# A change to a kernel

A Trainium2 kernel in raw Bass. Each change is traced through the code before it is run; then its result is given, and at the end why.

## The inputs

From the reference program:

~~~python
kernel_name = 'mk_xattn_ffn_d2_seqx_r4_5a370c'
~~~

The reference program's inputs, by name, type and shape:

~~~text
x: float32 [32, 128, 256]
ctx_1024: float32 [32, 128, 256]
mask_BxS_bk1: bool [32, 128]
L0_ffn_w12: float32 [8, 1024, 256]
L0_ffn_w3: float32 [8, 256, 512]
L0_ffn_gate_w: float32 [8, 256]
L1_ffn_w1: float32 [1024, 256]
L1_ffn_b1: float32 [1024]
L1_ffn_w2: float32 [256, 1024]
L1_ffn_b2: float32 [256]
~~~

## The kernel

This version passes the check below. Parts that the changes do not touch are left out, as marked.

~~~python
from contextlib import ExitStack
import concourse.bass as bass
from concourse import mybir
ALU = mybir.AluOpType
ACT = mybir.ActivationFunctionType
DT = mybir.dt
F32, F32R, F16, BF16 = DT.float32, DT.float32r, DT.float16, DT.bfloat16
I32, U32, U8 = DT.int32, DT.uint32, DT.uint8
AX_X = mybir.AxisListType.X
P = 128
T = 32
D = 256
DC = D // P
E = 8
H = 512
HC = H // P
F = 1024
FC = F // P
Q = 4
NQ = T // Q
R = 2 * Q
# ... lines 22 to 30 left out
RMS_EPS = 1e-6
QUANT_EPS = 1e-5
# ... lines 33 to 40 left out
def after(eng, sem, count):
    if not (isinstance(count, int) and count <= 0):
        eng.wait_ge(sem, count)
# ... lines 44 to 52 left out
    def post(self, ins):
        ins.then_inc(self.sem, 1)
        self.n += 1
    def join(self):
        self.eng.wait_ge(self.sem, self.start + self.n)
# ... lines 58 to 60 left out
def advance(sequence, n):
    for _ in range(n):
        next(sequence, None)
# ... lines 64 to 75 left out
        chain.post(dve.scalar_tensor_tensor(out=u, in0=u, scalar=-0.5, in1=v, op0=ALU.mult, op1=ALU.mult))
        yield
        chain.join()
        chain.post(dve.scalar_tensor_tensor(out=y, in0=u, scalar=1.5, in1=y, op0=ALU.add, op1=ALU.mult))
        yield
RSQRT_N = 11
# ... lines 82 to 92 left out
    chain.post(dve.scalar_tensor_tensor(out=var, in0=a, scalar=0.25, in1=var, op0=ALU.mult, op1=ALU.add))
    yield
MOMENTS_N = 7
NORM_N = MOMENTS_N + 1 + RSQRT_N
# ... lines 97 to 101 left out
def build(nc, x, c_rows, c_turned, mask, w12, w3, gate, w1, b1, w2, b2, out):
    z_rows = nc.dram_tensor("z_rows", (Z_ROWS, 2 * D), F16, kind="Internal").ap()
    y_rows = nc.dram_tensor("expert_rows", (NB * P, D), F32, kind="Internal").ap()
    whole = ExitStack()
    with whole:
# ... lines 107 to 110 left out
        PS = whole.enter_context(nc.psum_tensor("banks", [P, 8, 512], F32))
        X1 = sbw("x_rows", [P, T, D], F32)
        ident = sbw("ident", [P, P], F32)
        ident16 = sbw("ident16", [P, P], F16)
# ... lines 115 to 121 left out
        W12 = sbm("w12_parts", [P, E, 2, DC, 2 * H], F16)
# ... lines 123 to 140 left out
def attend0(nc, sem, PS, X1, ident, ident16, rowmask, place, prob, W12, W3H, W3L, w12_raw, wsc, blk_exp, blk_row,
            blk_inv, z_rows, xd, ctd, gate, mask, w12, w3):
    st = ExitStack()
    with st:
        def sb(name, shape, dt=F32):
            return st.enter_context(nc.sbuf_tensor(name, shape, dt))
        ones = sb("ones", [P, P])
        ones16 = sb("ones16", [P, P], F16)
        lower16 = sb("lower16", [P, P], F16)
# ... lines 150 to 163 left out
        zp = sb("z_parts", [P, ZP, 2 * D], F16)
# ... lines 165 to 167 left out
        ss = sb("square_sums", [P, 2 * E])
# ... lines 169 to 173 left out
        first = sb("first", [P, T, E], F16)
        second = sb("second", [P, T, E], F16)
        both = sb("both", [P, T, E], F16)
        a1 = sb("route_work1", [P, 8, E])
        a2 = sb("route_work2", [P, 8, E])
# ... lines 179 to 183 left out
        over, hot, hot2, be, br, dl, e2, r2, n_e, nblk, bend, shift = (
# ... lines 185 to 189 left out
        zeros = cT[:, 0, :].bitcast(F16)
# ... lines 191 to 205 left out
        squared, totalled, scaled = sem("w12_squared"), sem("w12_totalled"), sem("w12_scaled")
# ... lines 207 to 238 left out
        with nc.Block() as block:
# ... lines 240 to 311 left out
            def _(act):
                a = nc.scalar
                def square(n):
                    e, half = divmod(n, 2)
                    act.wait_ge(w12_in[e], 16)
                    cols = slice(half * 2 * H, (half + 1) * 2 * H)
                    a.activation(W3H[:, e, :, :].rearrange("p c d -> p (c d)").bitcast(BF16)[:, cols], raw12(e)[:, cols],
                                 ACT.Square, accum_out=ss[:, n:n + 1]).then_inc(squared, 1)
                def high_w12():
                    act.wait_ge(scaled, SCALE)
                    a.activation(part12(0, 0), raw12(0), ACT.Copy, scale=wsc[:, 0:1]).then_inc(w_high, 1)
# ... lines 323 to 335 left out
                def high_z(t):
                    after(act, scattered[t % ZP], 32 * (t // ZP))
                    act.wait_ge(z_made, t + 1)
                    a.activation(zp[:, t % ZP, 0:D], z[:, t % 2, :], ACT.Copy).then_inc(zh_made, 1)
                def keep_zt(t):
                    after(act, lg_made, t - 1)
                    act.wait_ge(zt_made, t + 1)
                    a.activation(zT[:, t % 2, :], PS[:, 4 + t % 2, 0:D], ACT.Copy).then_inc(zt_kept, 1)
# ... lines 344 to 358 left out
            def _(pe):
# ... lines 360 to 405 left out
                for s in range(STEPS):
# ... lines 407 to 414 left out
                    if s == T + 2:
                        pe.wait_ge(sm_made, T)
                        pe.wait_ge(squared, 2 * E)
                        pe.matmul(PS[:, 0, 0:2 * E], ones[:, :], ss[:, :], start=True, stop=True).then_inc(totalled, 1)
# ... lines 419 to 421 left out
            def _(dve):
# ... lines 423 to 492 left out
                def scale():
                    ch = Chain(dve, scaled, 0)
                    dve.wait_ge(totalled, 1)
                    sums = PS[:, 0, 0:2 * E].rearrange("p (e two) -> p e two", two=2)
                    ch.link(v.tensor_reduce(tot[:, :], sums, AX_X, ALU.add))
# ... lines 498 to 521 left out
                def choose(r):
# ... lines 523 to 529 left out
                    def pick(logits, top, code, one_hot):
                        ch.join()
                        ch.post(v.tensor_reduce(top[:, tt], logits, AX_X, ALU.max))
                        yield
                        ch.join()
                        ch.post(v.tensor_tensor(a1[:, 0:n, :], logits, over_e(top), ALU.is_equal))
                        yield
                        ch.join()
                        ch.post(v.tensor_tensor(a1[:, 0:n, :], a1[:, 0:n, :], rev, ALU.mult))
                        yield
                        ch.join()
                        ch.post(v.tensor_reduce(code[:, tt], a1[:, 0:n, :], AX_X, ALU.max))
# ... lines 542 to 550 left out
                    ch.post(v.scalar_tensor_tensor(out=a2[:, 0:n, :], in0=first[:, tt, :], scalar=-HUGE,
                                                   in1=LG[:, 0:n, :], op0=ALU.mult, op1=ALU.add))
                    yield
                    yield from pick(a2[:, 0:n, :], m2, c2, second)
# ... lines 555 to 557 left out
                def put_down(r):
# ... lines 559 to 566 left out
                    for k, hot_k in enumerate((first, second)):
                        ch.link(v.tensor_tensor(a4[:, 0:n, :], hot_k[:, tt, :], a3[:, 0:n, :], ALU.mult))
                        ch.link(v.tensor_reduce(pos[:, tt, k], a4[:, 0:n, :], AX_X, ALU.add))
                    ch.link(v.tensor_copy(put_at[:, tt, :], pos[:, tt, :]))
                    assert ch.n == PUT
                def block_tables():
# ... lines 573 to 578 left out
                    ch.link(v.tensor_reduce(nblk, over, AX_X, ALU.add))
# ... lines 580 to 586 left out
                    ch.link(v.tensor_reduce(be, hot[:, :, 0:E], AX_X, ALU.add))
                    ch.post(v.tensor_scalar(blk_exp[:, :], be, float(E - 1), None, ALU.min))
                    ch.link(v.tensor_tensor(hot, exp_e[:, :].unsqueeze(1).broadcast_to([P, NB, E + 1]),
                                            be.unsqueeze(2).broadcast_to([P, NB, E + 1]), ALU.is_equal))
                    ch.link(v.tensor_tensor(hot2, hot, shift.unsqueeze(1).broadcast_to([P, NB, E + 1]), ALU.mult))
                    ch.link(v.tensor_reduce(br, hot2, AX_X, ALU.add))
# ... lines 593 to 596 left out
                    ch.link(v.tensor_reduce(blk_inv[:, :], hot2[:, :, 0:E], AX_X, ALU.add))
                    for k, hot_k in enumerate((first, second)):
                        ch.link(v.tensor_tensor(moved, hot_k[:, :, :], shift[:, 0:E].unsqueeze(1).broadcast_to([P, T, E]),
                                                ALU.mult))
                        ch.link(v.tensor_reduce(gone, moved, AX_X, ALU.add))
                        ch.link(v.tensor_tensor(place[:, :, k], pos[:, :, k], gone, ALU.subtract))
                    dve.wait_ge(exped, 1)
                    ch.link(v.tensor_scalar(r2, e2, 1.0, None, ALU.add))
                    ch.link(v.reciprocal(prob[:, 0, :], r2))
# ... lines 606 to 618 left out
                advance(norms(0), NORM)
                dve.wait_ge(made, 10)
                norm_links = choice_links = iter(())
                for s in range(STEPS):
# ... lines 623 to 630 left out
                    advance(norm_links, 3)
                    advance(choice_links, 3)
                    for t in range(*x_stat_step.get(s, (0, 0))):
                        x_moments(t)
                    advance(norm_links, 2)
                    if 1 <= s <= T:
                        add_product(s - 1)
                    advance(norm_links, 2)
                    advance(choice_links, 3)
                    if s - 1 in z_tile:
                        low_z(z_tile[s - 1])
                    advance(norm_links, 2)
                    advance(choice_links, 2)
                    if 2 <= s <= T + 1:
                        x1_moments(s - 2)
                    advance(norm_links, NORM)
                    if s - 4 in last_z:
                        advance(choice_links, PICK)
# ... lines 649 to 660 left out
def experts(nc, sem, PS, W12, W3H, W3L, w12_raw, wsc, blk_inv, blk_exp, blk_row, z_rows, y_rows):
    st = ExitStack()
    with st:
        def sb(name, shape, dt=F32):
            return st.enter_context(nc.sbuf_tensor(name, shape, dt))
        zT = sb("z_turned", [P, ZB, 2 * DC, P], F16)
        win = sb("w12_of_block", [P, 2, 2, DC, 2 * H], F16)
# ... lines 668 to 683 left out
        with nc.Block() as block:
# ... lines 685 to 705 left out
            def _(pool):
                def prepare(e):
# ... lines 708 to 710 left out
                    for n in range(4):
                        cols = slice(n * H, (n + 1) * H)
                        ch.link(pool.tensor_scalar(raw[:, cols], raw[:, cols], wsc[:, e:e + 1], None, ALU.mult))
                        ch.link(pool.tensor_copy(high[:, cols], raw[:, cols]))
                        ch.link(pool.tensor_tensor(low[:, cols], raw[:, cols], high[:, cols], ALU.subtract))
# ... lines 716 to 725 left out
            def _(pe):
# ... lines 727 to 745 left out
                def down(j, u, e):
                    pe.wait_ge(gl_made, j + 1)
                    after(pe, ye_made, j - 1)
                    n = 0
                    for c in range(HC):
                        for gg, w in ((gh, W3L), (gh, W3H), (gl, W3H)):
                            mm = pe.matmul(PS[:, 6 + u, 0:D], gg[:, u, c * P:(c + 1) * P],
                                           w[:, e, c, :].rearrange("p a d -> p (a d)"),
                                           start=(n == 0), stop=(n == 3 * HC - 1))
                            n += 1
                            if n == 3 * HC - 2:
                                may_go_up(j + 2)
                    mm.then_inc(y_made, 1)
# ... lines 759 to 761 left out
                for j in range(NB):
# ... lines 763 to 767 left out
                    down(j, u, e[j % READ])
            @block.scalar
            def _(act):
# ... lines 771 to 776 left out
                def round_g(j, u):
                    after(act, y_made, j - 1)
                    act.wait_ge(g_made, j + 1)
                    a.activation(gh[:, u, :], g[:, :], ACT.Copy).then_inc(gh_made, 1)
                def keep_y(j, u):
                    after(act, ye_out[u], 8 * (j - u))
                    act.wait_ge(y_made, j + 1)
                    a.activation(ye[:, u, :], PS[:, 6 + u, 0:D], ACT.Copy).then_inc(ye_made, 1)
# ... lines 785 to 827 left out
def layer1(nc, sem, PS, X1, ident, ident16, rowmask, prob, place, y_rows, cd, ctd, b1, b2, w1, w2, od):
    st = ExitStack()
    with st:
        def sb(name, shape, dt=F32):
            return st.enter_context(nc.sbuf_tensor(name, shape, dt))
        w1q = sb("w1_ternary", [P, DC, F], F16)
        w2q = sb("w2_ternary", [P, FC, D], F16)
        wmean = sb("w_means", [P, 2])
        wmore = sb("w_means_by_step", [P, 2])
        magic = sb("magic", [P, 2])
        b3 = sb("b1_parts", [P, F], F32R)
        b2b = sb("b2_rows", [P, D])
        st3 = sb("x3_moments", [P, T, 6])
        low_sel = sb("mid_shares", [P, 5], F16)
        one16 = sb("ones16_ffn", [P, P], F16)
        w2mid = sb("w2_mid_parts", [P, D], F16)
        b1b = sb("b1_rows", [P, F])
        bh, bl = sb("b1_high", [P, F], F32R), sb("b1_low", [P, F])
        row = sb("row_masks", [P, 1])
        cs = sb("c1_in", [P, R, D])
        cTs = sb("c1_T_in", [P, R, DC * P])
        ones = sb("ones_ffn", [P, P])
        wst = sb("w_ffn_in", [P, 2, DC * F])
        sums = sb("abs_sums", [P, 2])
        rec = sb("w_scales", [P, 2])
        rows = sb("expert_rows_in", [P, Q, 2, D])
        qT = sb("q_T", [P, 2, D])
        qs = sb("q_neg", [P, R, D])
        ne = sb("neg_scores", [P, Q, P])
        least = sb("neg_max", [P, Q])
        pr = sb("exps", [P, Q, P])
        pT = sb("exps_T", [P, 2, P])
        total = sb("exp_sums", [P, Q])
        inv = sb("exp_invs", [P, Q])
        stt = sb("moments1_in", [P, R, 6])
        mean, var, rst, tmp, qsc, qbi = (sb(n, [P, R]) for n in (
            "means1", "vars1", "rstds1", "tmp1", "q_scales", "q_biases"))
        b_in = sem("b_in")
        b3_made = sem("b1_parts")
        c_in = [sem(f"c1_in{k}") for k in range(R)]
        r_in = [[sem(f"rows_in{k}{n}") for n in range(2)] for k in range(Q)]
        w_in = [sem("w1_in"), sem("w2_in")]
        w_summed, w_total, mean_made, rec_made, magic_made, w_round, w_sign = (sem("w_" + n) for n in (
            "summed", "totalled", "mean", "scale", "magic", "rounded", "ternary"))
        x2_half, x2_made, x2_stat, norms_made, q_made = (sem("a1_" + n) for n in (
            "x2_half", "x2", "x2_stat", "norms", "q"))
        qt_made, qt_kept, sc_made, ne_made, p_made = (sem("a1_" + n) for n in (
            "q_turned", "q_turned_kept", "scores", "neg_scores", "exps"))
        pt_made, pt_kept, inv_made, o_made, x3_made, x3_stat = (sem("a1_" + n) for n in (
            "pt_made", "pt_kept", "inverse", "out", "x3", "x3_stat"))
        LINKS = NORM_N + 2
        d = sb("x_centred", [P, R, D])
        xb = sb("x_plus_b2", [P, R, D])
# ... lines 881 to 895 stand in the diff
        fnorms, d_made, xb_made, am_made, t1_made, links1 = (sem("f_" + n) for n in (
            "norms", "centred", "x_b2", "amax", "x_rounded", "links1"))
        xt_made, xt_kept, h_made, gelu_made, sq_made, am2_made = (sem("f_" + n) for n in (
            "xt_made", "xt_kept", "h_psum", "gelu", "squares", "amax2"))
        links2, t2_made, ht_made, ht_kept_act, ht_kept_dve, y_made, fin_made = (sem("f_" + n) for n in (
# ... lines 901 to 908 stand in the diff
        def by_dve(t):
            return t % 4 == 3
        def wait_ht_kept(eng, t):
            if t >= 0:
                count = len([u for u in range(t + 1) if by_dve(u) == by_dve(t)])
                eng.wait_ge(ht_kept_dve if by_dve(t) else ht_kept_act, count)
        def at(i, k):
            return bass.ds(R * i + k, 1)
        def x_row(i, k):
            return X1[:, at(i, k), :].rearrange("p a d -> p (a d)")
        def schedule(eng, group):
            group(0)
            with eng.Fori(1, NR - 1) as i:
                group(i)
            group(NR - 1)
            group(NR)
        with nc.Block() as block:
            @block.sync
            def _(sp):
                def load(i, k):
                    after(sp, o_made, R * i + (k - (R - 1)))
                    sp.dma_start(cTs[:, k, :], ctd[:, at(i, k), :]).then_inc(c_in[k], 16)
                    sp.dma_start(cs[:, k, :], cd[:, at(i, k), :]).then_inc(c_in[k], 16)
                for n, w in enumerate((w1, w2)):
                    sp.dma_start(wst[:, n, :], w.rearrange("p c w -> p (c w)")).then_inc(w_in[n], 16)
                sp.dma_start(b1b[:, :], b1.partition_broadcast(P)).then_inc(b_in, 16)
                sp.dma_start(b2b[:, :], b2.partition_broadcast(P)).then_inc(b_in, 16)
                for k in range(R):
                    load(0, k)
                with sp.Fori(1, NR) as i:
                    for k in range(R):
                        load(i, k)
                for t in range(T):
                    sp.wait_ge(fin_made, t + 1)
                    sp.dma_start(od[:, t, :], fin[:, t % Q, :]).then_inc(o_out[t % Q], 16)
                sp.wait_ge(b_in, 32)
                for k in range(Q):
                    sp.wait_ge(o_out[k], 16 * NQ)
            @block.gpsimd
            def _(pool):
                def gathers(i):
# ... lines 950 to 971 left out
                def round_x(t):
                    after(pool, xt_made, t - 3)
                    pool.wait_ge(links1, L1 * (t // Q) + 3)
# ... lines 975 to 995 left out
            def _(act):
                a = nc.scalar
                def make_q(i, k):
                    after(act, qt_made, R * i + (k - (R - 1)))
                    apart(act, norms_made, LINKS * (2 * i + (k // Q + 1)))
                    a.activation(qs[:, k, :], x_row(i, k), ACT.Identity, scale=qsc[:, k:k + 1],
                                 bias=qbi[:, k:k + 1]).then_inc(q_made, 1)
                def keep_turned(i, k):
                    after(act, sc_made, R * i + (k - 1))
                    act.wait_ge(qt_made, R * i + (k + 1))
                    a.activation(qT[:, k % 2, :], PS[:, k % 2, 0:D], ACT.Copy).then_inc(qt_kept, 1)
                def exps(i, k):
                    after(act, pt_made, R * i + (k - 3))
                    after(act, inv_made, R * i + (k - 3))
                    act.wait_ge(ne_made, R * i + (k + 1))
                    a.activation(pr[:, k % Q, :], ne[:, k % Q, :], ACT.Exp, scale=-1.0,
                                 bias=least[:, k % Q:k % Q + 1], accum_out=total[:, k % Q:k % Q + 1]).then_inc(p_made, 1)
                def keep_pt(i, k):
                    after(act, o_made, R * i + (k - 1))
                    act.wait_ge(pt_made, R * i + (k + 1))
                    a.activation(pT[:, k % 2, :], PS[:, 3, 0:P], ACT.Copy).then_inc(pt_kept, 1)
                def wq(n):
                    return (w1q, w2q)[n][:, :, :].rearrange("p c d -> p (c d)")
                def size_w(n):
                    act.wait_ge(w_in[n], 16)
                    a.activation(wq(n), wst[:, n, :], ACT.Abs, accum_out=sums[:, n:n + 1]).then_inc(w_summed, 1)
                def round_w(n):
                    act.wait_ge(magic_made, 7)
                    act.wait_ge(rec_made, n + 1)
                    a.activation(wst[:, n, :], wst[:, n, :], ACT.Identity, scale=rec[:, n:n + 1],
                                 bias=magic[:, 0:1]).then_inc(w_round, 1)
                def sign_w(n):
                    act.wait_ge(w_round, n + 1)
                    a.activation(wq(n), wst[:, n, :], ACT.Sign, bias=magic[:, 1:2]).then_inc(w_sign, 1)
                def group(i):
                    for k in range(R):
                        at_tile(keep_turned, i, k, 0)
                        at_tile(make_q, i, k, -1)
                        at_tile(exps, i, k, 1)
                        at_tile(keep_pt, i, k, 2)
                        if isinstance(i, int) and i == 0 and k >= Q:
                            (round_w, sign_w)[k % 2](k // 2 - 2)
                size_w(0)
                size_w(1)
                make_q(0, 0)
                schedule(act, group)
                def gelu(t):
                    after(act, t2_made, t - (R - 1))
                    act.wait_ge(h_made, t + 1)
                    a.activation(h[:, t % R, :], PS[:, 1:3, :].rearrange("p a b -> p (a b)"), ACT.Gelu,
                                 scale=al[:, t % R:t % R + 1]).then_inc(gelu_made, 1)
# ... lines 1047 to 1055 stand in the diff
                    a.activation(hT[:, t % 2, :], PS[:, 3 + t % 2, :].bitcast(F16), ACT.Copy).then_inc(ht_kept_act, 1)
                for s in range(T + LATE):
                    if 1 <= s <= T:
# ... lines 1059 to 1066 stand in the diff
                    after(pe, qt_kept, R * i + (k - 1))
                    pe.wait_ge(q_made, R * i + (k + 1))
                    for c in range(DC):
                        mm = pe.transpose(PS[:, k % 2, c * P:(c + 1) * P], qs[:, k, c * P:(c + 1) * P], ident[:, :])
                    mm.then_inc(qt_made, 1)
                def scores(i, k):
                    after(pe, ne_made, R * i + k)
                    pe.wait_ge(qt_kept, R * i + (k + 1))
                    pe.wait_ge(c_in[k], 32 * i + 32)
                    for c in range(DC):
                        mm = pe.matmul(PS[:, 2, 0:P], qT[:, k % 2, c * P:(c + 1) * P],
                                       cTs[:, k, c * P:(c + 1) * P], start=(c == 0), stop=(c == DC - 1))
                    mm.then_inc(sc_made, 1)
                def turn_p(i, k):
                    after(pe, pt_kept, R * i + k)
                    pe.wait_ge(p_made, R * i + (k + 1))
                    pe.transpose(PS[:, 3, 0:P], pr[:, k % Q, :], ident[:, :]).then_inc(pt_made, 1)
                def product(i, k):
                    after(pe, x3_made, R * i + (k - 1))
                    pe.wait_ge(pt_kept, R * i + (k + 1))
                    pe.matmul(PS[:, 4 + k % 2, 0:D], pT[:, k % 2, :],
                              cs[:, k, :], start=True, stop=True)\
                        .then_inc(o_made, 1)
                def group(i):
                    for k in range(R):
                        at_tile(turn, i, k, 0)
                        at_tile(scores, i, k, 1)
                        at_tile(turn_p, i, k, 2)
                        at_tile(product, i, k, 3)
                def total(n):
                    pe.wait_ge(magic_made, 7)
                    pe.wait_ge(w_summed, n + 1)
                    pe.matmul(PS[:, 6 + n, 0:1], ones[:, :], sums[:, n:n + 1], start=True, stop=True).then_inc(w_total, 1)
                def mid_sums1():
                    pe.wait_ge(w_sign, 2)
                    pe.wait_ge(mean_made, 2)
                    for half in range(2):
                        for c in range(DC):
                            mm = pe.matmul(PS[0:5, 6 + half, :], low_sel[:, :], w1q[:, c, half * 512:(half + 1) * 512],
                                           start=(c == 0), stop=(c == DC - 1))
                    mm.then_inc(w_mid, 1)
# ... lines 1108 to 1121 left out
                def turn_x(t):
                    after(pe, xt_kept, t)
                    pe.wait_ge(t1_made, t + 1)
                    for c in range(DC):
                        mm = pe.transpose(PS[:, XT, 0:P].bitcast(F16)[:, c * P:(c + 1) * P],
                                          low_half(t1[:, t % Q, c * P:(c + 1) * P]), ident16[:, :])
                    mm.then_inc(xt_made, 1)
                def turn_b(b):
                    pe.wait_ge(links1, L1 * (b + 1))
                    after(pe, bt_kept, b)
                    for n in range(Q):
                        mm = pe.transpose(PS[0:3, BT, n * P:(n + 1) * P], ial3[:, n, :].bitcast(F32), ident[:, :])
                    mm.then_inc(bt_made, 1)
                def up(t):
                    if t % Q == 0:
                        pe.wait_ge(bt_kept, t // Q + 1)
                    after(pe, gelu_made, t)
                    pe.wait_ge(xt_kept, t + 1)
                    for c in range(DC):
                        for half in range(2):
                            pe.matmul(PS[:, 1 + half, :], x1T[:, t % 2, c * P:(c + 1) * P],
                                      w1q[:, c, half * 512:(half + 1) * 512], start=(c == 0), stop=False)
                    for half in range(2):
                        mm = pe.matmul(PS[:, 1 + half, :], ialT[:, t // Q % 2, (t % Q) * P:(t % Q + 1) * P],
                                       b3[:, half * 512:(half + 1) * 512], start=False, stop=True)
                    mm.then_inc(h_made, 1)
                def turn_h(t):
                    wait_ht_kept(pe, t - 2)
                    pe.wait_ge(t2_made, t + 1)
                    for c in range(FC):
                        mm = pe.transpose(PS[:, 3 + t % 2, :].bitcast(F16)[:, c * P:(c + 1) * P],
                                          low_half(t2[:, t % 2, c * P:(c + 1) * P]), ident16[:, :])
                    mm.then_inc(ht_made, 1)
                def down(t):
                    after(pe, fin_made, t - 1)
                    wait_ht_kept(pe, t)
                    bank = PS[:, YS[t % 2], 0:D]
                    pe.matmul(bank, one16[0:2, :], w2mid[0:2, :], start=True, stop=False)
                    for c in range(FC):
                        mm = pe.matmul(bank, hT[:, t % 2, c * P:(c + 1) * P], w2q[:, c, :], start=False, stop=(c == FC - 1))
                    mm.then_inc(y_made, 1)
                pe.wait_ge(w2_mid, 1)
                turn_x(0)
                turn_b(0)
                pe.wait_ge(qt_kept, T)
                pe.wait_ge(ne_made, T)
                pe.wait_ge(pt_kept, T)
                pe.wait_ge(x3_made, T)
                for s in range(T + LATE):
                    if s < T:
                        up(s)
                    if s + 1 < T:
# ... lines 1174 to 1183 stand in the diff
                def sum_rows(i, k):
                    dve.wait_ge(r_in[k % Q][0], 16 * (2 * i + (k // Q + 1)))
                    v.scalar_tensor_tensor(out=x_row(i, k), in0=rows[:, k % Q, 0, :], scalar=prob[:, 0, at(i, k)],
                                           in1=x_row(i, k), op0=ALU.mult, op1=ALU.add).then_inc(x2_half, 1)
                def sum_rows2(i, k):
                    dve.wait_ge(r_in[k % Q][1], 16 * (2 * i + (k // Q + 1)))
                    dve.wait_ge(x2_half, R * i + (k + 1))
                    v.scalar_tensor_tensor(out=x_row(i, k), in0=rows[:, k % Q, 1, :], scalar=prob[:, 1, at(i, k)],
                                           in1=x_row(i, k), op0=ALU.mult, op1=ALU.add).then_inc(x2_made, 1)
                def moments_x(i, k):
                    apart(dve, x2_made, R * i + (k + 1))
                    v.bn_stats(stt[:, k, :], x_row(i, k)).then_inc(x2_stat, 1)
                def norms(i, half):
                    dve.wait_ge(x2_stat, R * i + (half + 1) * Q)
                    after(dve, q_made, R * i + (half * Q - Q))
                    ch = Chain(dve, norms_made, LINKS * (2 * i + half))
                    part = slice(half * Q, (half + 1) * Q)
                    yield from moments(v, ch, stt[:, part, :], mean[:, part], var[:, part], tmp[:, part])
                    ch.join()
                    ch.post(v.tensor_scalar(var[:, part], var[:, part], LN_EPS, None, ALU.add))
                    yield
                    yield from rsqrt_steps(v, ch, rst[:, part], var[:, part], tmp[:, part])
                    ch.join()
                    ch.post(v.tensor_scalar(qsc[:, part], rst[:, part], -1.0 / 16.0, None, ALU.mult))
                    yield
                    ch.join()
                    ch.post(v.scalar_tensor_tensor(out=qbi[:, part], in0=mean[:, part], scalar=-1.0, in1=qsc[:, part],
                                                   op0=ALU.mult, op1=ALU.mult))
                    assert ch.n == LINKS
                def masked(i, k):
                    after(dve, p_made, R * i + (k - 3))
                    dve.wait_ge(sc_made, R * i + (k + 1))
                    v.tensor_scalar(ne[:, k % Q, :], PS[:, 2, 0:P], rowmask[:, at(i, k)], HUGE, ALU.add, ALU.min,
                                    accum_out=least[:, k % Q:k % Q + 1]).then_inc(ne_made, 1)
                def invert(i, k):
                    after(dve, x3_made, R * i + (k - 3))
                    dve.wait_ge(p_made, R * i + (k + 1))
                    v.reciprocal(inv[:, k % Q:k % Q + 1], total[:, k % Q:k % Q + 1]).then_inc(inv_made, 1)
                def add_out(i, k):
                    dve.wait_ge(o_made, R * i + (k + 1))
                    dve.wait_ge(inv_made, R * i + (k + 1))
# ... lines 1225 to 1237 left out
                def group(i):
                    for k in range(R):
# ... lines 1240 to 1245 left out
                        advance(chain, 1)
                        if m >= 1:
                            at_tile(sum_rows2, i, k, 1 - R)
                            advance(chain, 1)
                        at_tile(add_out, i, k, 4)
                        advance(chain, 1)
                        at_tile(invert, i, k, 3)
                        advance(chain, 1)
                        at_tile(moments_x3, i, k, 5)
                        advance(chain, 1 if m < 3 else LINKS)
# ... lines 1256 to 1270 left out
                def mean_of(n):
                    dve.wait_ge(w_total, n + 1)
                    v.tensor_scalar(wmean[:, n:n + 1], PS[:, 6 + n, 0:1], 1.0 / (D * F), QUANT_EPS, ALU.mult, ALU.max)\
                        .then_inc(mean_made, 1)
                    dve.wait_ge(mean_made, n + 1)
                    v.reciprocal(rec[:, n:n + 1], wmean[:, n:n + 1]).then_inc(rec_made, 1)
                front(0, 0)
                advance(norms(0, 0), LINKS)
# ... lines 1279 to 1281 left out
                def ffn_norms(t0, t1, before):
                    cols = slice(t0, t1)
                    ch = Chain(dve, fnorms, before)
                    m, vr, y, u = (a[:, cols] for a in (fmean, fvar, frst, ftmp))
                    dve.wait_ge(x3_stat, t1)
                    ch.post(v.tensor_tensor(m, st3[:, cols, 1], st3[:, cols, 4], ALU.add))
                    ch.join()
                    ch.post(v.tensor_scalar(m, m, 0.5, None, ALU.mult))
                    ch.post(v.tensor_tensor(u, st3[:, cols, 1], st3[:, cols, 4], ALU.subtract))
                    ch.post(v.tensor_tensor(vr, st3[:, cols, 2], st3[:, cols, 5], ALU.add))
                    yield
                    ch.join()
                    ch.post(v.tensor_scalar(vr, vr, 1.0 / D, None, ALU.mult))
                    ch.post(v.tensor_tensor(u, u, u, ALU.mult))
                    yield
                    ch.join()
                    ch.post(v.scalar_tensor_tensor(out=vr, in0=u, scalar=0.25, in1=vr, op0=ALU.mult, op1=ALU.add))
                    yield
                    ch.join()
                    ch.post(v.tensor_scalar(vr, vr, 1.0 + RMS_EPS, RMS_EPS * LN_EPS, ALU.mult, ALU.add))
                    yield
                    yield from rsqrt_steps(v, ch, y, vr, u)
                    ch.join()
                    assert ch.n == NORM_N
                def largest_x(t):
                    dve.wait_ge(d_made, t + 1)
                    v.tensor_reduce(am[:, t % R:t % R + 1], d[:, t % R, :], AX_X, ALU.max, apply_absolute_value=True)\
                        .then_inc(am_made, 1)
                def scale_x(b):
                    c0 = b % 2 * Q
                    cols = slice(c0, c0 + Q)
                    dve.wait_ge(am_made, Q * b + Q)
                    after(dve, t1_made, Q * (b - 1))
                    after(dve, gelu_made, Q * (b - 1))
                    after(dve, bt_made, b)
                    ch = Chain(dve, links1, L1 * b)
                    ch.post(v.tensor_scalar(a1[:, :], am[:, cols], QUANT_EPS * (RMS_EPS * LN_EPS) ** 0.5, 1.0 / 127.0,
                                            ALU.max, ALU.mult))
                    ch.post(v.tensor_tensor(ar[:, :], am[:, cols], frst[:, Q * b:Q * b + Q], ALU.mult))
                    yield
                    ch.join()
                    ch.post(v.reciprocal(k1[:, cols], a1[:, :]))
                    ch.post(v.tensor_scalar(al[:, cols], ar[:, :], QUANT_EPS, wmore[:, 0:1], ALU.max, ALU.mult))
                    yield
                    ch.join()
                    ch.post(v.reciprocal(ial[:, :], al[:, cols]))
                    yield
                    ch.join()
                    ch.post(v.tensor_copy(ial3[:, :, 0:2], ial[:, :].unsqueeze(2).broadcast_to([P, Q, 2])))
                    yield
                    ch.join()
                    ch.post(v.tensor_tensor(ial3[:, :, 2], ial[:, :], ial3[:, :, 0].bitcast(F32), ALU.subtract))
                    assert ch.n == L1
                def keep_xt(t):
                    after(dve, h_made, t - 1)
                    dve.wait_ge(xt_made, t + 1)
                    v.tensor_copy(x1T[:, t % 2, :], PS[:, XT, 0:P].bitcast(F16)).then_inc(xt_kept, 1)
                def keep_b(b):
                    after(dve, h_made, Q * (b - 1))
# ... lines 1341 to 1372 stand in the diff
                    after(dve, y_made, t - 1)
                    dve.wait_ge(ht_made, t + 1)
                    v.tensor_copy(hT[:, t % 2, :], PS[:, 3 + t % 2, :].bitcast(F16)).then_inc(ht_kept_dve, 1)
                def finish(t):
                    after(dve, o_out[t % Q], 16 * (t // Q))
                    dve.wait_ge(links2, L2 * (t // Q + 1))
                    dve.wait_ge(xb_made, t + 1)
                    dve.wait_ge(y_made, t + 1)
                    v.scalar_tensor_tensor(out=fin[:, t % Q, :], in0=PS[:, YS[t % 2], 0:D], scalar=be[:, t % R:t % R + 1],
                                           in1=xb[:, t % R, :], op0=ALU.mult, op1=ALU.add).then_inc(fin_made, 1)
                def mid_parts():
                    dve.wait_ge(w_mid, 1)
                    for half in range(2):
                        cols = slice(half * 512, (half + 1) * 512)
                        v.tensor_tensor(b3[0:5, cols], PS[0:5, 6 + half, :], b3[0:5, cols].bitcast(F32), ALU.add)\
                            .then_inc(b3_mid, 1)
                def mid_parts2():
                    dve.wait_ge(w_mid, 2)
                    v.tensor_copy(w2mid[0:2, :], PS[0:2, 6, 0:D]).then_inc(w2_mid, 1)
                dve.wait_ge(mean_made, 2)
                v.tensor_scalar(wmore[:, :], wmean[:, :], LOW_STEP / 127.0, None, ALU.mult).then_inc(bt_set, 1)
                v.memset(ialT[:, :, :].bitcast(F32), 0.0).then_inc(bt_set, 1)
                dve.wait_ge(bt_set, 2)
                v.memset(ialT[0:5, :, :].bitcast(F32), 1.0).then_inc(bt_set, 1)
                group(0)
                with dve.Fori(1, NR - 1) as i:
                    group(i)
                group(NR - 1)
                mid_parts()
                mid_parts2()
                early = ffn_norms(0, R, 0)
                advance(early, NORM_N)
                group(NR)
                dve.wait_ge(bt_set, 3)
                for t in range(R):
                    largest_x(t)
                advance(scale_x(0), L1)
                late = ffn_norms(R, T, NORM_N)
                advance(late, 4)
                keep_xt(0)
                keep_b(0)
                advance(late, NORM_N)
                chain_h, chain_x = iter(()), iter(())
                for s in range(T + LATE):
                    if s + 1 < T:
                        keep_xt(s + 1)
# ... lines 1419 to 1442 stand in the diff
                        largest_x(s + R)
def by_rows(a):
    return a.transpose(1, 0, 2)
def by_chunks(a):
    o, d = a.shape
    return a.reshape(o, d // P, P).transpose(2, 1, 0)
def kernel(x, ctx_1024, mask_BxS_bk1, L0_ffn_w12, L0_ffn_w3, L0_ffn_gate_w, L1_ffn_w1, L1_ffn_b1, L1_ffn_w2, L1_ffn_b2):
    import numpy as np
    import concourse.bacc as bacc
    from concourse.bass_utils import run_bass_kernel_spmd
    nc = bacc.Bacc("TRN2", target_bir_lowering=False, num_devices=1)
    ctx = np.asarray(ctx_1024)
    w12, w3 = np.asarray(L0_ffn_w12), np.asarray(L0_ffn_w3)
    laid = {
        "x": by_rows(np.asarray(x)),
        "ctx_rows": by_rows(ctx),
        "ctx_turned": ctx.reshape(T, P, DC, P).transpose(3, 0, 2, 1).reshape(P, T, DC * P),
        "mask": np.asarray(mask_BxS_bk1).astype(np.uint8).T,
        "w12": w12.reshape(E, 2 * H, DC, P).transpose(3, 0, 2, 1).reshape(P, E, DC * 2 * H),
        "w3": w3.reshape(E, D, HC, P).transpose(3, 0, 2, 1),
        "gate": by_chunks(np.asarray(L0_ffn_gate_w)),
        "w1": by_chunks(np.asarray(L1_ffn_w1)),
        "b1": np.asarray(L1_ffn_b1),
        "w2": by_chunks(np.asarray(L1_ffn_w2)),
        "b2": np.asarray(L1_ffn_b2),
    }
    arrays, args = {}, []
    for name, a in laid.items():
        a = np.ascontiguousarray(a)
        arrays[f"in_{name}"] = a
        args.append(nc.dram_tensor(f"in_{name}", a.shape, mybir.dt.from_np(a.dtype), kind="ExternalInput").ap())
    out = nc.dram_tensor("out", (P, T, D), F32, kind="ExternalOutput").ap()
    build(nc, *args, out)
    r = run_bass_kernel_spmd(nc, [arrays], core_ids=[0])
    return np.ascontiguousarray(r.results[0]["out"].transpose(1, 0, 2))
~~~

## The check

Each version is built for the chip and then run in the instruction-level simulator with its race detector on. The run must end, and the outputs must be finite and agree with the reference within bounds. A version can fail by a data race, a semaphore race, a deadlock, NaN or inf, wrong values, a read of memory that it has not written, or a refusal by the build. The simulator fills memory that was never written with NaN and refuses most reads of bytes that still belong to an earlier tile. The race detector takes semaphore waits and drains, with what follows from them, as order. Queue order serves between TensorE's matmuls and transposes, except in the row-tile case below; on another engine it does not order a compute instruction's write after an earlier compute instruction's read, whatever the distance. It also counts as data races, when nothing orders them, two engines on one PSUM bank and 32-partition quadrant, reads included; two matmuls from different row tiles of one tiling mode into one bank and quadrant; and two Pool instructions in which different Q7 cores both read or both write the same 16 partitions, the cores being counted from each operand's start partition. A wait on an engine's compute instruction covers its earlier compute instructions. Most reads of SBUF or PSUM bytes last written under another tensor's name are refused, padding included.

## Change 1, to the kernel above

~~~diff
--- before.py
+++ after.py
@@ -881,15 +881,16 @@
         t1 = sb("x_rounded", [P, Q, D])
         x1T = sb("x_steps_T", [P, 2, DC * P], F16)
         h = sb("hidden_ffn", [P, R, F])
-        junk = sb("squares", [P, F], BF16)
+        sq = sb("squares", [P, 2, F])
+        size = sb("squares_seen", [P, F], BF16)
         t2 = sb("h_rounded", [P, 2, F])
         hT = sb("h_steps_T", [P, 2, FC * P], F16)
         fin = sb("rows_out", [P, Q, D])
         fmean, fvar, frst, ftmp = (sb("ffn_" + n, [P, T]) for n in ("mean", "var", "rst", "tmp"))
         am, al, be, am2, k1, k2, ss = (sb("ffn_" + n, [P, R]) for n in (
             "amax", "alpha", "beta", "amax2", "k1", "k2", "squares"))
-        a1, ar, ial, a2, r2, v2, tm2, ah = (sb("ffn_" + n, [P, Q]) for n in (
-            "clip", "scaled", "alpha_inv", "clip2", "rst2", "var2", "tmp2", "scaled2"))
+        a1, ar, ial, a2, ah = (sb("ffn_" + n, [P, Q]) for n in ("clip", "scaled", "alpha_inv", "amax2_kept", "scaled2"))
+        r2, v2, tm2 = (sb("ffn_" + n, [P, 2 * Q]) for n in ("rst2", "var2", "tmp2"))
         ial3 = sb("ffn_alpha_inv_parts", [P, Q, 3], F32R)
         ialT = sb("ffn_alpha_inv_T", [P, 2, Q * P], F32R)
         w_mid, b3_mid, w2_mid = sem("w_mid_sums"), sem("b1_mid_parts"), sem("w2_mid_parts")
@@ -901,8 +902,9 @@
             "links2", "h_rounded", "ht_made", "ht_kept_act", "ht_kept_dve", "y_psum", "final"))
         o_out = [sem(f"out_stored{k}") for k in range(Q)]
         bt_set, bt_made, bt_kept = (sem("f_" + n) for n in ("alpha_set", "alpha_turned", "alpha_kept"))
-        L1, L2 = 7, 5 + RSQRT_N
-        LATE = 9
+        L1, L2 = 7, 6 + RSQRT_N
+        K2_AT = 3 + RSQRT_N
+        LATE = 10
         XT, BT, YS = 7, 6, (5, 0)
         def low_half(a):
             return a.bitcast(F16).rearrange("p (d two) -> p d two", two=2)[:, :, 0]
@@ -1047,9 +1049,9 @@
                 def square(t):
                     if t % Q == 0:
                         after(act, links2, L2 * (t // Q - 2) + 3)
-                    after(act, sq_made, t)
+                    after(act, am2_made, t - 1)
                     act.wait_ge(gelu_made, t + 1)
-                    a.activation(junk[:, :], h[:, t % R, :], ACT.Square, accum_out=ss[:, t % R:t % R + 1]).then_inc(sq_made, 1)
+                    a.activation(sq[:, t % 2, :], h[:, t % R, :], ACT.Square, accum_out=ss[:, t % R:t % R + 1]).then_inc(sq_made, 1)
                 def keep_ht(t):
                     after(act, y_made, t - 1)
                     act.wait_ge(ht_made, t + 1)
@@ -1059,8 +1061,8 @@
                         square(s - 1)
                     if s < T:
                         gelu(s)
-                    if 0 <= s - 6 < T and not by_dve(s - 6):
-                        keep_ht(s - 6)
+                    if 0 <= s - 7 < T and not by_dve(s - 7):
+                        keep_ht(s - 7)
             @block.tensor
             def _(pe):
                 def turn(i, k):
@@ -1174,10 +1176,10 @@
                         turn_x(s + 1)
                     if s % Q == 1 and s + 3 < T:
                         turn_b(s // Q + 1)
-                    if 0 <= s - 7 < T:
-                        down(s - 7)
-                    if 0 <= s - 5 < T:
-                        turn_h(s - 5)
+                    if 0 <= s - 8 < T:
+                        down(s - 8)
+                    if 0 <= s - 6 < T:
+                        turn_h(s - 6)
             @block.vector
             def _(dve):
                 v = nc.vector
@@ -1341,32 +1343,32 @@
                     dve.wait_ge(bt_made, b + 1)
                     v.tensor_copy(ialT[0:3, b % 2, :], PS[0:3, BT, :]).then_inc(bt_kept, 1)
                 def largest_h(t):
-                    dve.wait_ge(gelu_made, t + 1)
-                    v.tensor_reduce(am2[:, t % R:t % R + 1], h[:, t % R, :], AX_X, ALU.max, apply_absolute_value=True)\
-                        .then_inc(am2_made, 1)
+                    dve.wait_ge(sq_made, t + 1)
+                    v.tensor_scalar(size[:, :], sq[:, t % 2, :], 1.0, 0.0, ALU.mult, ALU.max,
+                                    accum_out=am2[:, t % R:t % R + 1]).then_inc(am2_made, 1)
                 def scale_h(b):
                     c0 = b % 2 * Q
                     cols = slice(c0, c0 + Q)
                     ch = Chain(dve, links2, L2 * b)
                     dve.wait_ge(am2_made, Q * b + Q)
-                    ch.post(v.tensor_scalar(a2[:, :], am2[:, cols], QUANT_EPS * RMS_EPS ** 0.5, 1.0 / 127.0, ALU.max, ALU.mult))
-                    yield
-                    ch.join()
-                    ch.post(v.reciprocal(k2[:, cols], a2[:, :]))
-                    yield
-                    dve.wait_ge(sq_made, Q * b + Q)
-                    ch.post(v.tensor_scalar(v2[:, :], ss[:, cols], 1.0 / F, RMS_EPS, ALU.mult, ALU.add))
+                    ch.post(v.tensor_scalar(v2[:, Q:], am2[:, cols], QUANT_EPS ** 2 * RMS_EPS, None, ALU.max))
+                    ch.post(v.tensor_scalar(v2[:, 0:Q], ss[:, cols], 1.0 / F, RMS_EPS, ALU.mult, ALU.add))
                     yield
                     yield from rsqrt_steps(v, ch, r2[:, :], v2[:, :], tm2[:, :])
                     ch.join()
-                    ch.post(v.tensor_tensor(ah[:, :], am2[:, cols], r2[:, :], ALU.mult))
-                    yield
-                    ch.join()
-                    ch.post(v.tensor_scalar(be[:, cols], ah[:, :], QUANT_EPS, wmore[:, 1:2], ALU.max, ALU.mult))
+                    ch.post(v.tensor_scalar(k2[:, cols], r2[:, Q:], 127.0, None, ALU.mult))
+                    ch.post(v.tensor_tensor(a2[:, :], v2[:, Q:], r2[:, Q:], ALU.mult))
+                    yield
+                    ch.join()
+                    ch.post(v.scalar_tensor_tensor(out=ah[:, :], in0=a2[:, :], scalar=1.0 / 127.0, in1=r2[:, 0:Q],
+                                                   op0=ALU.mult, op1=ALU.mult))
+                    yield
+                    ch.join()
+                    ch.post(v.tensor_scalar(be[:, cols], ah[:, :], QUANT_EPS / 127.0, wmore[:, 1:2], ALU.max, ALU.mult))
                     assert ch.n == L2
                 def round_h(t):
                     after(dve, ht_made, t - 1)
-                    dve.wait_ge(links2, L2 * (t // Q) + 2)
+                    dve.wait_ge(links2, L2 * (t // Q) + K2_AT)
                     v.tensor_scalar(t2[:, t % 2, :], h[:, t % R, :], k2[:, t % R:t % R + 1], ROUND_LOW, ALU.mult, ALU.add)\
                         .then_inc(t2_made, 1)
                 def keep_ht(t):
@@ -1419,24 +1421,24 @@
                     if s % Q == 0 and s + Q < T:
                         chain_x = scale_x(s // Q + 1)
                         advance(chain_x, 2)
-                    if 0 <= s - 5 < T:
-                        round_h(s - 5)
+                    if 0 <= s - 6 < T:
+                        round_h(s - 6)
                     advance(chain_x, 1)
-                    advance(chain_h, 2)
+                    advance(chain_h, 3)
                     if 0 <= s - 1 < T:
                         largest_h(s - 1)
                     advance(chain_x, 1)
-                    advance(chain_h, 2)
-                    if 0 <= s - 6 < T and by_dve(s - 6):
-                        keep_ht(s - 6)
+                    advance(chain_h, 3)
+                    if 0 <= s - 7 < T and by_dve(s - 7):
+                        keep_ht(s - 7)
                     if s % Q == 0 and 0 < s <= T:
                         advance(chain_h, L2)
                         chain_h = scale_h(s // Q - 1)
-                        advance(chain_h, 2)
-                    if 0 <= s - 8 < T:
-                        finish(s - 8)
+                        advance(chain_h, 3)
+                    if 0 <= s - 9 < T:
+                        finish(s - 9)
                     advance(chain_x, L1)
-                    advance(chain_h, 2)
+                    advance(chain_h, 3)
                     if s % Q == 2 and s + 2 < T:
                         keep_b(s // Q + 1)
                     if s + R < T:
~~~

### Trace

1. Hunks in order.
- Allocation: `junk` (BF16) goes. `sq` [P,2,F] F32 and `size` [P,F] BF16 arrive. `a2` is renamed, and `r2`, `v2`, `tm2` grow to 2Q columns.
- Constants: `L2 = 6 + RSQRT_N`, `K2_AT = 3 + RSQRT_N`, `LATE = 10`.
- ACT `square`: waits on `am2_made` at t-1 and writes `sq[:, t % 2]`. ACT `keep_ht` moves to s-7.
- PE: `down` moves to s-8 and `turn_h` to s-6.
- DVE `largest_h`: reads `sq`, writes `size`, and accumulates the maximum into `am2`.
- DVE `scale_h`: rewritten around one joint rsqrt of the mean square and the maximum square. `round_h` waits for `K2_AT`.
- DVE loop: `round_h` at s-6, `keep_ht` at s-7, `finish` at s-9, and chain advances of 3.

2. Space. Per partition, the layer-1 tensors come to about: weights and biases 26.5 KiB, `cs`+`cTs` 16, `wst` 16, `rows` 8, `qT`/`qs`/`ne`/`pr`/`pT` 15, `d`+`xb` 16, `t1` 4, `x1T` 1, `h` 32, `sq` 8, `size` 2, `t2` 8, `hT` 4, `fin` 4, `ialT` 4, small ones about 2. That is about 166 KiB. `X1` adds 32 and the identities 0.75, giving about 199 KiB against about 208 usable. Some whole-kernel tensors are left out, so the total is not complete, but no overflow is shown.

3. Operand legality. `tensor_scalar` with `accum_out` already runs in `masked`, where op1 `ALU.min` yields the minimum. With op1 `ALU.max` the accumulator is the maximum of sq, as intended. Input, output and accumulator are all in SBUF. `size` is a discarded BF16 output, and `am2` is F32. No refusal is visible.

4. Is `sq` safe with two slots? `square(2)` writes slot 0 after `am2_made >= 1`, so `largest_h(0)` is complete. `square(t)` waits for t-1, which covers `largest_h(t-2)`, the last reader of that slot. It also covers `square(t-2)`, because `largest_h(t-2)` waited for it. For t = 0 and 1 the slots are fresh. `largest_h(t)` waits `sq_made >= t+1`. Closed.

5. Does `h` still have its readers ordered? `gelu(t)` waits `t2_made >= t-7`, hence `round_h(t-8)`. DVE issued `largest_h(t-8)` before that and had waited `sq_made >= t-7` there, so the ACT read by `square(t-8)` is also ordered. `gelu(8)` needs `round_h(0)`, issued at s=6. No cycle arises.

6. `ss` and `am2`. For t=8, `square` waits `links2 >= 3`. The `ss` read is post 2 of block 0, so post 3 covers it. `scale_h(0)` waits `am2_made >= 4`, and DVE has already passed `sq_made >= 4` inside `largest_h(3)`. `am2` slots are rewritten from t=8, after block 0's chain joins. These close.

7. Counts. `scale_h` posts 2 (`v2` halves), 11 (rsqrt), 2 (`k2`, `a2`), 1 (`ah`), 1 (`be`), total 17 = `L2`. `k2` is post 14 = `K2_AT`. The assertion holds, given `RSQRT_N` posts inside the helper.

8. Does the chain reach `k2` in time? The visible steps suggest about 15 advances, taking one yield per rsqrt post; some helper lines are left out. Block 0 starts at s=4: 3 advances at creation and 3 after `finish` make 6. At s=5 there are 3, 3 and 3, making 15. `round_h(0)` comes at s=6 and needs 14, already posted. For a middle block b=3, creation is at s=16 and `round_h(12)` at s=18. For the last, b=7: creation at s=32, `round_h(28)` at s=34, and `finish(31)` at s=40. The loop runs s=0..41, so everything finishes.

9. `be` and `k2` reuse. `be` for block b is written at s=4b+5. The last reader of its old columns is `finish(4b-5)` at s=4b+4, followed by chain posts whose later joins cover it. The old `k2` reader `round_h(4b-5)` is at s=4b+1, likewise covered.

10. PE and copy shifts. At step s, `turn_h(s-6)` meets `round_h(s-6)`; copies are at s-7, `down` at s-8, `finish` at s-9. `turn_h(t)` waits for the copy of t-2, and `down(t)` for `fin_made >= t-1`, which is `finish(t-2)` at s=t+7, before `down(t)` at s=t+8. The hidden Pool order of `xb` is not printed.

11. Is `size` written twice with no wait between? `largest_h(t)` and `largest_h(t+1)` both write all of it. The second waits `sq_made >= t+2`, and `square(t+1)` waits only `am2_made >= t`, which is `largest_h(t-1)`. At s%4 = 2 and 3 `chain_h` is exhausted, so no join covers it there. Other DVE instructions lie between, and nobody reads `size`, so its bytes are harmless. The removed `after(act, sq_made, t)` did order this kind of overwrite for `junk`. The stated rule names write-after-read on DVE, not write-after-write, so this stays an open race risk.

12. Values: is the rescaling preserved? Before, `k2` = 1/(amax/127) = 127/amax. Now `k2` = 127·rsqrt(amax²), the same. The floor squares correctly: `QUANT_EPS ** 2 * RMS_EPS`.

13. The output factor before: `ah` = amax·r, `be` = max(ah, eps)·`wmore`. `wmore` is `wmean` times `LOW_STEP / 127.0`, so `be` = amax·r·wmean·LOW_STEP/127, which undoes the 127 in `k2` once.

14. The output factor now: `a2` = v2·rsqrt(v2) = amax. `ah` = a2·(1/127)·r, and `be` = max(ah, eps/127)·`wmore`. The line `v.tensor_scalar(wmore[:, :], wmean[:, :], LOW_STEP / 127.0, ...)` is unchanged for both columns. Does anything else absorb a second 127? `t2` is still h·k2 + ROUND_LOW, `w2q` and `w2mid` are untouched, and `finish` uses `be` directly. Nothing absorbs it. For amax·r = 4, the old factor is 4/127 and the new one 4/16129, both times wmean·LOW_STEP.

15. Consequence: the second FFN matrix product enters every output row at 1/127 of its size. `finish` gives `be`·y + `xb`, so the result is essentially the residual with bias. It is finite and wrong by about 99% of the FFN term, on every tile.

16. Ranking. The doubled 1/127 is certain on every schedule. The unordered overwrite of `size` would be reported earlier if the detector counts same-engine write-after-write with instructions between, which is not established. The forecast is finite but wrong outputs, with a data race on `size` as the alternative.

Verdict before the run: it gives wrong values (chance of passing: 4 in 100).

### Result

The version failed with a data race.

~~~text
RaceCondition: Single-core race (core 0)
WRITE(squares_seen) without proper synchronization with prior op WRITE(squares_seen) which is DVE instruction #1162, but this WRITE is only synchronized with DVE instructions through #1161.
Prior Instruction I-17100 : DVE TensorScalarPtr wait:S[f_squares]>=1 out=[dt.bfloat16@squares_seen_set:[[1024, 128], [1, 1024]], dt.float32@ffn_amax2_set:[[8, 128], [1, 1]]] in=[dt.float32@squares_set:[[2048, 128], [1, 1024]], 1, 0] op0=AluOpType.mult reverse0=False op1=AluOpType.max reverse1=False apply_transpose=False is_tensor_scalar_addr=False is_scalar_tensor_tensor=False is_tensor_tensor_scan=False negate_second_output=False  update:S[f_amax2]++1
Current Instruction I-17107 : DVE TensorScalarPtr wait:S[f_squares]>=2 out=[dt.bfloat16@squares_seen_set:[[1024, 128], [1, 1024]], dt.float32@ffn_amax2_set+1:[[8, 128], [1, 1]]] in=[dt.float32@squares_set+1024:[[2048, 128], [1, 1024]], 1, 0] op0=AluOpType.mult reverse0=False op1=AluOpType.max reverse1=False apply_transpose=False is_tensor_scalar_addr=False is_scalar_tensor_tensor=False is_tensor_tensor_scan=False negate_second_output=False  update:S[f_amax2]++1
~~~

## Trying a fix

Step 11 found it: the message's #1162 is `largest_h(0)`, and I-17107, `largest_h(1)`, is ordered only through #1161. A repair must wait for the previous pass; `am2_made` counts it without new space. Steps 13 to 15 name a second fault, the doubled 1/127, mended too.

~~~diff
--- before.py
+++ after.py
@@ -1344,4 +1344,5 @@
                     v.tensor_copy(ialT[0:3, b % 2, :], PS[0:3, BT, :]).then_inc(bt_kept, 1)
                 def largest_h(t):
+                    after(dve, am2_made, t)
                     dve.wait_ge(sq_made, t + 1)
                     v.tensor_scalar(size[:, :], sq[:, t % 2, :], 1.0, 0.0, ALU.mult, ALU.max,
@@ -1361,9 +1362,8 @@
                     yield
                     ch.join()
-                    ch.post(v.scalar_tensor_tensor(out=ah[:, :], in0=a2[:, :], scalar=1.0 / 127.0, in1=r2[:, 0:Q],
-                                                   op0=ALU.mult, op1=ALU.mult))
-                    yield
-                    ch.join()
-                    ch.post(v.tensor_scalar(be[:, cols], ah[:, :], QUANT_EPS / 127.0, wmore[:, 1:2], ALU.max, ALU.mult))
+                    ch.post(v.tensor_tensor(ah[:, :], a2[:, :], r2[:, 0:Q], ALU.mult))
+                    yield
+                    ch.join()
+                    ch.post(v.tensor_scalar(be[:, cols], ah[:, :], QUANT_EPS, wmore[:, 1:2], ALU.max, ALU.mult))
                     assert ch.n == L2
                 def round_h(t):
~~~

`largest_h(t)` now waits for `largest_h(t-1)`, issued earlier on the same engine, so the overwrite of `size` is ordered and no cycle arises. `be` regains its single 1/127 from `wmore`; the chain still posts 17, and no space is added. The main risk is the left-out Pool order around `xb` after `finish` moved one step later: a deadlock there would have been hidden by the early race. Chance of passing: 80 in 100.

The patched version passed the check.

The run confirms that the patched version clears the race and agrees with the reference; it was not run on a chip. The 1/127 hunk was not tested alone. The Pool order in the forecast was a guess at left-out lines, and no deadlock came. The added wait orders each overwrite of `size`; it answers the check and changes no result, while the 1/127 hunk changes the values. A wait for the previous pass is not the only repair, as the try had it: two `size` slots by `t % 2` would also close it, since `largest_h(t)` follows `square(t)`, which follows `largest_h(t-2)`.

## Why change 1 failed

The deciding rule is the check's: the detector "takes semaphore waits and drains, with what follows from them, as order", and between conflicting compute instructions of one engine queue order serves only TensorE's matmuls and transposes, except in the row-tile case. Before the change, `largest_h` was a `tensor_reduce` whose one output was the `am2` column `t % R`, so successive calls shared no output.

The second fault's rule: a scale divided out must come back once, and `wmore` already carries that 1/127.

On a chip, nothing printed reads `size`, and the two calls put their accumulators in different `am2` columns, so overlapping writes would spoil no result. Only the checker objects.

The trace in hindsight. Step 11 found the pair pattern but let it go: "The stated rule names write-after-read on DVE, not write-after-write, so this stays an open race risk." The check already said that waits and drains are what count as order, with a queue exception for TensorE only, so a DVE overwrite without a wait is a race. Intervening instructions and unread bytes do not alter that. Its reason with `chain_h` is also too wide: from s = 6 on, the joins made late in the step before, at s % 4 = 1, cover the pair whose second write falls at s % 4 = 2. The reported pair falls at s = 1 and 2, before the first `scale_h`.

Step 16 then ranked the value fault first, although the race is equally certain and is met as the instructions execute, before outputs are compared.

Steps 13 and 14 hold by arithmetic. The patched version lacks the value fault, since it uses `ah` = `a2`·`r2` and the floor `QUANT_EPS`. The size of the error that step 15 gives was not run.

To carry over. When successive instructions on an engine other than TensorE write the same bytes, a discard output included, find the semaphore wait or drain that orders each write after the previous one, directly or through other waits. Check the first calls too, which here come before `chain_h` starts. Under this checker neither queue order on such an engine nor the absence of readers excuses a missing one.
